# Retention layer with gated feed-forward, two sequences per core

A Trainium2 kernel in raw Bass for eight cores, and a series of changes to it. Each change is traced through the code, then its result is given.

Each core handles two sequences of 2048 tokens: it normalises rows into `xn`, transposes them into `xnT`, and projects Q, K, V and gate values per head in blocks of 512 tokens. While block bi is projected, `Ret.slot` runs most of the retention steps of the block before it: `scores`, `upd`, `out` and `gate` on chunks of 128 tokens. A feed-forward pass follows with `wgu` and `wd_sb`, and `tile_out` combines it with the attention output and the input rows. Work is recorded per engine in a `Lane` and replayed in order, and tokens of a semaphore and a count order the engines and the DMAs. Weight buffers, the four `ring` banks and the paired buffers are reused, guarded by tokens such as `w_use`, `ring_free`, `blk_free` and `xn_free`.

## The inputs

The reference program's inputs, by name, type and shape, before any split over the cores:

~~~text
L0_attn_x: float32 [16, 2048, 1024]
L0_attn_Wq: float32 [1024, 1024]
L0_attn_Wk: float32 [1024, 1024]
L0_attn_Wv: float32 [1024, 2048]
L0_attn_Wg: float32 [1024, 2048]
L0_attn_Wo: float32 [2048, 1024]
L0_attn_gn_weight: float32 [512]
L0_ffn_w_gate: int32 [3072, 1024]
L0_ffn_w_up: int32 [3072, 1024]
L0_ffn_w_down: int32 [1024, 3072]
~~~

## The kernel

This version passes the check below.

~~~python
import numpy as np
import ml_dtypes
import concourse.bass as bass
import concourse.mybir as mybir
from concourse.bass_utils import run_bass_kernel_spmd
BF = ml_dtypes.bfloat16
F32 = mybir.dt.float32
BF16 = mybir.dt.bfloat16
I32 = mybir.dt.int32
AF = mybir.ActivationFunctionType
ALU = mybir.AluOpType
NCORE = 8
SEQ = 2
T = 2048
D = 1024
H = 4
DV = 512
KC = D // 128
HID = 3072
HM = HID // 128
NB = 4
NCH = 16
EPS = 1e-5
Q127 = 1.0 / 127.0
SQRT2 = 1.4142135623730951
MAGIC = float(0x5F3759DF)
GAMMAS = [1.0 - 2.0 ** (-5.0 - h) for h in range(H)]
GC = [g ** 128 for g in GAMMAS]
class Sem:
    def __init__(self, nc, name):
        self.h = nc.alloc_semaphore(name)
        self.n = 0
class Lane:
    def __init__(self):
        self.q = []
        self.seen = {}
    def wait(self, *toks):
        for tok in toks:
            if tok is None:
                continue
            sem, v = tok
            if v <= 0 or self.seen.get(sem, 0) >= v:
                continue
            self.seen[sem] = v
            self.q.append((None, sem, v))
    def do(self, fn, sem=None, k=1):
        self.q.append((fn, sem, k))
        if sem is None:
            return None
        sem.n += k
        return (sem, sem.n)
    def replay(self, eng):
        for fn, sem, k in self.q:
            if fn is None:
                eng.wait_ge(sem.h, k)
            else:
                ins = fn(eng)
                if sem is not None:
                    ins.then_inc(sem.h, k)
def _host_consts():
    f = np.arange(128, dtype=np.float64)
    inv_freq = 1.0 / (10000.0 ** (2.0 * f / 256.0))
    ang = np.outer(inv_freq, np.arange(T, dtype=np.float64))
    cosb = np.cos(ang).astype(BF)
    sinb = np.sin(ang).astype(BF)
    j = np.arange(128)
    idm = np.zeros((128, 256), dtype=np.float64)
    idm[:, 0:128] = np.eye(128)
    idm[:, 128:256] = (j[None, :] >= j[:, None])
    sml = np.zeros((128, 8), dtype=np.float64)
    for h in range(H):
        sml[:, h] = GAMMAS[h] ** (127.0 - j)
        c = GAMMAS[h] ** (j + 1.0) / 16.0
        sml[:, 4 + h] = 1024.0 * EPS / (c * c)
    return cosb, sinb, idm.astype(BF), sml.astype(np.float32)
def build_nc():
    nc = bass.Bass("TRN2", target_bir_lowering=False)
    DT = nc.dram_tensor
    x_d = DT("x", [SEQ * T, D], F32, kind="ExternalInput")
    wq_d = DT("wq", [H, 128, 2048], F32, kind="ExternalInput")
    wk_d = DT("wk", [H, 128, 2048], F32, kind="ExternalInput")
    wv_d = DT("wv", [H, 128, 4096], F32, kind="ExternalInput")
    wg_d = DT("wgt", [H, 128, 4096], F32, kind="ExternalInput")
    wo_d = DT("wo", [128, 16 * D], F32, kind="ExternalInput")
    gn_d = DT("gn", [128, 4], F32, kind="ExternalInput")
    fgw_d = DT("fgw", [HM, 128, D], I32, kind="ExternalInput")
    fuw_d = DT("fuw", [HM, 128, D], I32, kind="ExternalInput")
    fdw_d = DT("fdw", [128, HM * D], I32, kind="ExternalInput")
    cos_d = DT("cosb", [128, T], BF16, kind="ExternalInput")
    sin_d = DT("sinb", [128, T], BF16, kind="ExternalInput")
    idm_d = DT("idm", [128, 256], BF16, kind="ExternalInput")
    sml_d = DT("sml", [128, 8], F32, kind="ExternalInput")
    wgu_bf = DT("wgu_bf", [HM, 128, 2048], BF16, kind="Internal")
    og_sp = DT("og_sp", [SEQ * NCH, 128, 2048], BF16, kind="Internal")
    out_d = DT("out", [SEQ * T, D], F32, kind="ExternalOutput")
    base = (nc.sbuf_base + 31) // 32 * 32
    room = (nc.sbuf_usable_end - base) // 32 * 32
    nc.alloc_sbuf_tensor("arena", [128, room // 2], BF16)
    pos = [base]
    def at(name, cols, dt, offset):
        return nc.alloc_sbuf_tensor_at(name, [128, cols], dt, offset=offset)
    def take(nbytes):
        o = pos[0]
        pos[0] += (nbytes + 31) // 32 * 32
        assert pos[0] <= base + room, (pos[0], base + room)
        return o
    def new(name, cols, dt):
        return at(name, cols, dt, take(cols * (4 if dt == F32 else 2)))
    cos_sb = new("cos_sb", T, BF16)
    sin_sb = new("sin_sb", T, BF16)
    idm_sb = new("idm_sb", 256, BF16)
    sml_sb = new("sml_sb", 8, F32)
    gn_sb = new("gn_sb", 4, F32)
    ss_sb = new("ss_sb", 4, F32)
    st_sb = new("st_sb", 2 * 12, F32)
    mv_sb = new("mv_sb", 2 * 2, F32)
    nl_sb = new("nl_sb", 2 * 4, F32)
    nr_sb = new("nr_sb", 4 * 4, F32)
    xnT = new("xnT", KC * T, BF16)
    o_wo = take(32768)
    wo_sb = at("wo_sb", 16 * D, BF16, o_wo)
    xa = at("xa", 8 * D, F32, o_wo)
    r1 = take(24576)
    wgu = at("wgu", 6 * 2048, BF16, r1)
    r2 = take(49152)
    wd_sb = at("wd_sb", HM * D, BF16, r2)
    WB = []
    for nm, o in (("A", r1), ("B", r2), ("C", r2 + 24576)):
        WB.append((at("wq" + nm, 2048, BF16, o), at("wk" + nm, 2048, BF16, o + 4096),
                   at("wv" + nm, 4096, BF16, o + 8192), at("wg" + nm, 4096, BF16, o + 16384)))
    r3 = take(24576)
    hT = at("hT", HM * 512, BF16, r3)
    BL = []
    for i in range(2):
        o = r3 + 12288 * i
        BL.append((at(f"qT{i}", 1024, BF16, o), at(f"kT{i}", 1024, BF16, o + 2048),
                   at(f"vt{i}", 2048, BF16, o + 4096), at(f"gg{i}", 2048, BF16, o + 8192)))
    z1 = take(8192)
    ogl = at("ogl", 2 * 2048, BF16, z1)
    Sb = [at("S0", 1024, BF16, z1), at("S1", 1024, BF16, z1 + 2048)]
    eraw = at("eraw", 2 * 1024, BF16, z1 + 4096)
    z2 = take(8192)
    ropeA = at("ropeA", 1024, BF16, z2)
    ropeB = at("ropeB", 1024, BF16, z2 + 2048)
    og = at("og", 4 * 512, BF16, z2 + 4096)
    z3 = take(4096)
    ktok = at("ktok", 2 * 1024, BF16, z3)
    ox = [at("ox0", D, F32, z3), at("ox1", D, F32, z2), at("ox2", D, F32, z2 + 4096)]
    z4 = take(4096)
    g2 = at("g2", D, F32, z4)
    atm = at("atm", 2 * 128, BF16, z4)
    dump = at("dump", 512, BF16, z4 + 512)
    st0 = at("st0", 4 * 12, F32, z4 + 1536)
    mv0 = at("mv0", 4 * 2, F32, z4 + 1536 + 256)
    nl0 = at("nl0", 20, F32, z4 + 1536 + 320)
    sg = new("sg", 3 * 512, BF16)
    xl = new("xl", 2 * D, F32)
    xn = new("xn", 2 * D, BF16)
    ring = [nc.alloc_psum_tensor(f"R{i}", [128, 512], F32) for i in range(4)]
    OA = nc.alloc_psum_tensor("OA", [128, 1024], F32)
    U = nc.alloc_psum_tensor("U", [128, 1024], F32)
    S = {n: Sem(nc, n) for n in (
        "pe act dve poolc const gn wo0 wgH "
        "xl0 xl1 xa0 xa1 xa2 xa3 xa4 xa5 xa6 xa7 ox0 ox1 ox2 st0 st1 st2 "
        "ogs0 ogs1 ogs2 ogs3 kt0 kt1 xt0 xt1 xt2 xt3 ogl0 ogl1 cs0 cs1 cs2 cs3 "
        "wgu0 wgu1 wgu2 wgu3 wgu4 wgu5 wdb wdc pc0 pc1 pc2 pc3 "
        "wqA wkA wvA wgA wqB wkB wvB wgB wqC wkC wvC wgC").split()}
    PE, ACT, DVE, POOL, SP = Lane(), Lane(), Lane(), Lane(), Lane()
    sPE, sACT, sDVE, sPC = S["pe"], S["act"], S["dve"], S["poolc"]
    def dma(lane, sem, out, in_):
        return lane.do(lambda e: e.dma_start(out=out, in_=in_), sem, 16)
    def dma_t(sem, out, in_):
        return SP.do(lambda e: e.dma_start_transpose(out=out, in_=in_), sem, 16)
    ring_free = [None] * 4
    ring_i = [0]
    free = {"U": None, ("O", 0): None, ("O", 1): None}
    g2_free = [None]
    w_tok = {}
    w_use = [None] * 3
    w_half = [None]
    xn_tok = {}
    xl_tok, xl_free = [None] * 2, [None] * 2
    xn_free = [None] * 2
    blk_free = [dict(q=None, k=None, v=None, g=None) for _ in range(2)]
    rope_tok, v_tok, g_tok = {}, {}, {}
    rope_last = [None]
    ox_tok, ox_free = [None] * 3, [None] * 3
    kt_tok, kt_free = {}, [None] * 2
    eraw_free = [None] * 2
    t_const = [None]
    gn_tok = [None]
    def consts():
        for o_, i_ in ((idm_sb, idm_d), (sml_sb, sml_d)):
            t_const[0] = dma(SP, S["const"], o_[:, :], i_[:, :])
    def gn_load():
        gn_tok[0] = dma(SP, S["gn"], gn_sb[:, :], gn_d[:, :])
    cs_tok = [None] * NB
    def cs_load(n):
        for o_, i_ in ((cos_sb, cos_d), (sin_sb, sin_d)):
            cs_tok[n] = dma(SP, S[f"cs{n}"], o_[:, n * 512:(n + 1) * 512], i_[:, n * 512:(n + 1) * 512])
    def rsqrt16(lane, sem, tok, v, y, a, z):
        lane.wait(tok)
        t = lane.do(lambda e: e.tensor_scalar(out=y.bitcast(I32), in0=v.bitcast(I32), scalar1=-0.5,
                                              scalar2=MAGIC, op0=ALU.mult, op1=ALU.add), sem)
        for p, q, c in ((y, z, -3.0), (z, y, -12.0)):
            lane.wait(t)
            t = lane.do(lambda e, p=p: e.tensor_scalar(out=a, in0=p, scalar1=p, scalar2=v,
                                                       op0=ALU.mult, op1=ALU.mult), sem)
            lane.wait(t)
            t = lane.do(lambda e, p=p, q=q, c=c: e.tensor_scalar(out=q, in0=a, scalar1=c, scalar2=p,
                                                                 op0=ALU.add, op1=ALU.mult), sem)
        return t
    def ln_load(s, t):
        b = t % 2
        SP.wait(xl_free[b])
        row = s * T + t * 128
        xl_tok[b] = dma(SP, S[f"xl{b}"], xl[:, b * D:(b + 1) * D], x_d[row:row + 128, :])
    def ln_norm(s, t):
        b = t % 2
        xs = xl[:, b * D:(b + 1) * D]
        DVE.wait(xl_tok[b])
        DVE.do(lambda e: e.bn_stats(out=st_sb[:, b * 12:b * 12 + 6], in_=xs[:, 0:512]))
        t0 = DVE.do(lambda e: e.bn_stats(out=st_sb[:, b * 12 + 6:b * 12 + 12], in_=xs[:, 512:1024]), sDVE)
        DVE.wait(t0)
        t1 = DVE.do(lambda e: e.bn_aggr(out=mv_sb[:, b * 2:b * 2 + 2], in_=st_sb[:, b * 12:b * 12 + 12]), sDVE)
        DVE.wait(t1)
        v_ = nl_sb[:, b * 4:b * 4 + 1]
        t2 = DVE.do(lambda e: e.tensor_scalar(out=v_, in0=mv_sb[:, b * 2 + 1:b * 2 + 2],
                                              scalar1=256.0, scalar2=256.0 * EPS, op0=ALU.mult, op1=ALU.add), sDVE)
        t2 = rsqrt16(DVE, sDVE, t2, v_, nl_sb[:, b * 4 + 1:b * 4 + 2], nl_sb[:, b * 4 + 2:b * 4 + 3],
                     nl_sb[:, b * 4 + 3:b * 4 + 4])
        DVE.wait(t2, xn_free[b])
        t3 = DVE.do(lambda e: e.tensor_scalar(out=xn[:, b * D:(b + 1) * D], in0=xs,
                                              scalar1=mv_sb[:, b * 2:b * 2 + 1],
                                              scalar2=nl_sb[:, b * 4 + 1:b * 4 + 2],
                                              op0=ALU.subtract, op1=ALU.mult), sDVE)
        xl_free[b] = t3
        return t3
    xa_tok, xa_free = [None] * 8, [None] * 8
    def xa_load(t):
        q = t % 8
        SP.wait(xa_free[q])
        xa_tok[q] = dma(SP, S[f"xa{q}"], xa[:, q * D:(q + 1) * D], x_d[t * 128:(t + 1) * 128, :])
    st_last = [None] * 4
    def ln0_stats(t):
        c = t % 4
        xs = xa[:, (t % 8) * D:(t % 8 + 1) * D]
        DVE.wait(xa_tok[t % 8], st_last[c])
        DVE.do(lambda e: e.bn_stats(out=st0[:, c * 12:c * 12 + 6], in_=xs[:, 0:512]))
        t0 = DVE.do(lambda e: e.bn_stats(out=st0[:, c * 12 + 6:c * 12 + 12], in_=xs[:, 512:1024]), sDVE)
        DVE.wait(t0)
        st_last[c] = DVE.do(lambda e: e.bn_aggr(out=mv0[:, c * 2:c * 2 + 2],
                                                in_=st0[:, c * 12:c * 12 + 12]), sDVE)
    def ln0_chain(c0, m):
        v, y, z, a, nb = (nl0[:, o + c0:o + c0 + m] for o in (0, 4, 8, 12, 16))
        mv = mv0[:, 2 * c0:2 * (c0 + m)].rearrange("p (t w) -> p w t", w=2)
        DVE.wait(st_last[c0 + m - 1])
        t = DVE.do(lambda e: e.tensor_scalar(out=v, in0=mv[:, 1, :], scalar1=256.0, scalar2=256.0 * EPS,
                                             op0=ALU.mult, op1=ALU.add), sDVE)
        DVE.wait(t)
        t = DVE.do(lambda e: e.tensor_scalar(out=y.bitcast(I32), in0=v.bitcast(I32), scalar1=-0.5,
                                             scalar2=MAGIC, op0=ALU.mult, op1=ALU.add), sDVE)
        for p, q, k in ((y, z, -3.0), (z, y, -12.0)):
            DVE.wait(t)
            t = DVE.do(lambda e, p=p: e.tensor_mul(out=a, in0=p, in1=p), sDVE)
            DVE.wait(t)
            t = DVE.do(lambda e: e.tensor_mul(out=a, in0=a, in1=v), sDVE)
            DVE.wait(t)
            t = DVE.do(lambda e, p=p, q=q, k=k: e.scalar_tensor_tensor(out=q, in0=a, scalar=k, in1=p,
                                                                       op0=ALU.add, op1=ALU.mult), sDVE)
        DVE.wait(t)
        return DVE.do(lambda e: e.scalar_tensor_tensor(out=nb, in0=mv[:, 0, :], scalar=-1.0, in1=y,
                                                       op0=ALU.mult, op1=ALU.mult), sDVE)
    def ln0_apply(t, t_chain, act):
        c, b = t % 4, t % 2
        xs = xa[:, (t % 8) * D:(t % 8 + 1) * D]
        dst = xn[:, b * D:(b + 1) * D]
        if not act:
            DVE.wait(t_chain, xn_free[b])
            tok = DVE.do(lambda e: e.tensor_scalar(out=dst, in0=xs, scalar1=mv0[:, c * 2:c * 2 + 1],
                                                   scalar2=nl0[:, 4 + c:5 + c],
                                                   op0=ALU.subtract, op1=ALU.mult), sDVE)
        else:
            ACT.wait(t_chain, xn_free[b])
            tok = ACT.do(lambda e: e.activation(out=dst, in_=xs, func=AF.Identity, scale=nl0[:, 4 + c:5 + c],
                                                bias=nl0[:, 16 + c:17 + c]), sACT)
        xa_free[t % 8] = tok
        st_last[c] = tok
        return tok
    def ln_trans_pe(t, t_norm):
        b = t % 2
        r = ring_i[0] % 4
        ring_i[0] += 1
        X = ring[r][:, :].bitcast(BF16)
        PE.wait(t_const[0], t_norm, ring_free[r])
        def tr(e):
            for k in range(KC):
                ins = e.transpose(X[:, k * 128:(k + 1) * 128],
                                  xn[:, b * D + k * 128:b * D + (k + 1) * 128], idm_sb[:, 0:128])
            return ins
        t_pe = PE.do(tr, sPE)
        xn_free[b] = t_pe
        ACT.wait(t_pe)
        dst = xnT[:, :].rearrange("p (k t) -> p k t", k=KC)[:, :, t * 128:(t + 1) * 128]
        src = X.rearrange("p (k t) -> p k t", k=KC)
        ring_free[r] = ACT.do(lambda e: e.copy(out=dst, in_=src), sACT)
        xn_tok[(0, t)] = ring_free[r]
    def ln_trans(s, t, t_norm, t_room=None):
        b = t % 2
        SP.wait(t_norm, t_room)
        dst = xnT[:, :].rearrange("p (k t) -> p k t", k=KC)[:, :, t * 128:(t + 1) * 128]
        xn_tok[(s, t)] = xn_free[b] = dma_t(S[f"xt{t % 4}"], dst, xn[:, b * D:(b + 1) * D])
    def group(mm, *toks):
        r = ring_i[0] % 4
        ring_i[0] += 1
        PE.wait(ring_free[r], *toks)
        def go(e):
            for k in range(KC):
                l, m = mm(k)
                ins = e.matmul(ring[r][:, :], l, m, start=(k == 0), stop=(k == KC - 1))
            return ins
        return r, PE.do(go, sPE)
    def g_qk(s, bi, which, d):
        h, n = bi // 4, bi % 4
        wi = (0, 1, 2, 1)[h]
        w = WB[wi][which]
        r, tok = group(lambda k: (w[:, k * 256 + d * 128:k * 256 + (d + 1) * 128],
                                  xnT[:, k * T + n * 512:k * T + (n + 1) * 512]),
                       w_tok[(s, h, which)], *(xn_tok[(s, 4 * n + u)] for u in range(4)))
        e0 = which * 1024 + d * 512
        ACT.wait(tok, eraw_free[which])
        t_ev = ACT.do(lambda e: e.copy(out=eraw[:, e0:e0 + 512], in_=ring[r][:, :]), sACT)
        ring_free[r] = t_ev
        if d == 1:
            rope(s, bi, which, t_ev)
    def rope(s, bi, which, t_ev):
        n, sl = bi % 4, bi % 2
        er = eraw[:, which * 1024:(which + 1) * 1024].rearrange("p (d t) -> p d t", d=2)
        c_ = cos_sb[:, n * 512:(n + 1) * 512].unsqueeze(1).to_broadcast([128, 2, 512])
        s_ = sin_sb[:, n * 512:(n + 1) * 512].unsqueeze(1).to_broadcast([128, 2, 512])
        A3 = ropeA[:, :].rearrange("p (d t) -> p d t", d=2)
        B3 = ropeB[:, :].rearrange("p (d t) -> p d t", d=2)
        dst = BL[sl][which]
        DVE.wait(cs_tok[n], t_ev, rope_last[0])
        DVE.do(lambda e: e.tensor_mul(out=A3, in0=er, in1=c_))
        t1 = DVE.do(lambda e: e.tensor_mul(out=B3, in0=er, in1=s_), sDVE)
        eraw_free[which] = t1
        DVE.wait(t1, blk_free[sl]["q" if which == 0 else "k"])
        DVE.do(lambda e: e.tensor_sub(out=dst[:, 0:512], in0=ropeA[:, 0:512], in1=ropeB[:, 512:1024]))
        rope_tok[(s, bi, which)] = DVE.do(
            lambda e: e.tensor_add(out=dst[:, 512:1024], in0=ropeA[:, 512:1024], in1=ropeB[:, 0:512]), sDVE)
        rope_last[0] = rope_tok[(s, bi, which)]
        if which == 1:
            SP.wait(rope_last[0], kt_free[sl], ox_free[0])
            kt_tok[(s, bi)] = dma_t(S[f"kt{sl}"], ktok[:, sl * 1024:(sl + 1) * 1024].rearrange("p (c t) -> p c t", c=8),
                                    dst[:, :])
    def g_vg(s, bi, which, cc):
        h, n, sl = bi // 4, bi % 4, bi % 2
        wi = (0, 1, 2, 1)[h]
        w = WB[wi][which]
        t0 = n * 512 + cc * 128
        r, tok = group(lambda k: (xnT[:, k * T + t0:k * T + t0 + 128], w[:, k * 512:(k + 1) * 512]),
                       w_tok[(s, h, which)], w_half[0] if which == 3 else None, xn_tok[(s, 4 * n + cc)])
        dst = BL[sl][which][:, cc * 512:(cc + 1) * 512]
        if which == 2:
            ACT.wait(t_const[0], tok, blk_free[sl]["v"])
            t_ev = ACT.do(lambda e: e.activation(out=dst, in_=ring[r][:, :], func=AF.Identity,
                                                 scale=sml_sb[:, h:h + 1]), sACT)
            v_tok[(s, bi, cc)] = t_ev
        else:
            ACT.wait(tok, blk_free[sl]["g"])
            t_ev = ACT.do(lambda e: e.activation(out=dst, in_=ring[r][:, :], func=AF.Silu), sACT)
            g_tok[(s, bi, cc)] = t_ev
        ring_free[r] = t_ev
        if which == 3 and cc == 3:
            w_use[wi] = tok
    def proj(s, bi, g):
        if g < 4:
            g_qk(s, bi, g // 2, g % 2)
        else:
            g_vg(s, bi, 2 if g < 8 else 3, g % 4)
    class Ret:
        def __init__(self, s):
            self.s = s
            self.m, self.u, self.o, self.st, self.sq, self.og, self.r = ({} for _ in range(7))
            self.store = [None] * 4
            self.og_room = ox_free[2]
        def where(self, i):
            h, c = i // 16, i % 16
            bi = h * 4 + c // 4
            return h, c, bi, c % 4, bi % 2
        def scores(self, i):
            h, c, bi, cc, sl = self.where(i)
            qT, kT = BL[sl][0], BL[sl][1]
            r = ring_i[0] % 4
            ring_i[0] += 1
            PE.wait(rope_tok[(self.s, bi, 0)], rope_tok[(self.s, bi, 1)], ring_free[r])
            def sc(e):
                for d in range(2):
                    o = d * 512 + cc * 128
                    ins = e.matmul(ring[r][:, 0:128], kT[:, o:o + 128], qT[:, o:o + 128],
                                   start=(d == 0), stop=(d == 1))
                return ins
            t_at = PE.do(sc, sPE)
            DVE.wait(t_const[0], t_at, self.o.get(i - 2), g2_free[0])
            a = (i % 2) * 128
            self.m[i] = DVE.do(lambda e: e.scalar_tensor_tensor(
                out=atm[:, a:a + 128], in0=ring[r][:, 0:128], scalar=float(1.0 / GC[h]),
                in1=idm_sb[:, 128:256], op0=ALU.mult, op1=ALU.mult), sDVE)
            ring_free[r] = self.m[i]
        def upd(self, i):
            h, c, bi, cc, sl = self.where(i)
            if c == 15:
                return
            vt = BL[sl][2]
            b = sl * 1024 + cc * 128
            PE.wait(kt_tok[(self.s, bi)], v_tok[(self.s, bi, cc)], free["U"])
            def um(e):
                for d in range(2):
                    ins = e.matmul(U[:, d * 512:(d + 1) * 512], ktok[:, b + d * 512:b + d * 512 + 128],
                                   vt[:, cc * 512:(cc + 1) * 512], start=True, stop=True)
                return ins
            self.u[i] = PE.do(um, sPE)
            if cc == 3 or c == 14:
                kt_free[sl] = self.u[i]
            DVE.wait(self.u[i], self.o.get(i - 1))
            dst, src = Sb[(c + 1) % 2], Sb[c % 2]
            if c == 0:
                self.st[i + 1] = DVE.do(lambda e: e.tensor_copy(out=dst[:, :], in_=U[:, :]), sDVE)
            else:
                DVE.wait(self.st[i])
                self.st[i + 1] = DVE.do(lambda e: e.scalar_tensor_tensor(
                    out=dst[:, :], in0=src[:, :], scalar=float(GC[h]), in1=U[:, :],
                    op0=ALU.mult, op1=ALU.add), sDVE)
            free["U"] = self.st[i + 1]
        def out(self, i):
            h, c, bi, cc, sl = self.where(i)
            qT, vt = BL[sl][0], BL[sl][2]
            a = (i % 2) * 128
            ob = (i % 2) * 512
            PE.wait(self.m[i], v_tok[(self.s, bi, cc)], free["O", i % 2])
            if c > 0:
                PE.wait(self.st[i])
            def om(e):
                ins = e.matmul(OA[:, ob:ob + 512], atm[:, a:a + 128], vt[:, cc * 512:(cc + 1) * 512],
                               start=True, stop=(c == 0))
                if c > 0:
                    for d in range(2):
                        o = d * 512 + cc * 128
                        ins = e.matmul(OA[:, ob:ob + 512], qT[:, o:o + 128],
                                       Sb[c % 2][:, d * 512:(d + 1) * 512], start=False, stop=(d == 1))
                return ins
            self.o[i] = PE.do(om, sPE)
            ACT.wait(self.o[i], self.og.get(i - 4), self.sq.get(i - 1), g2_free[0])
            self.sq[i] = ACT.do(lambda e: e.activation(
                out=dump[:, :], in_=OA[:, ob:ob + 512], func=AF.Square, scale=SQRT2,
                accum_out=ss_sb[:, i % 4:i % 4 + 1]), sACT)
            q = i % 4
            POOL.wait(t_const[0], self.sq[i], self.og.get(i - 4))
            v_ = nr_sb[:, 4 * q:4 * q + 1]
            t = POOL.do(lambda e: e.tensor_scalar(
                out=v_, in0=ss_sb[:, q:q + 1], scalar1=sml_sb[:, 4 + h:5 + h], scalar2=None,
                op0=ALU.add), sPC)
            self.r[i] = rsqrt16(POOL, sPC, t, v_, nr_sb[:, 4 * q + 1:4 * q + 2],
                                nr_sb[:, 4 * q + 2:4 * q + 3], nr_sb[:, 4 * q + 3:4 * q + 4])
            if cc == 3:
                for w in "qkv":
                    blk_free[sl][w] = self.o[i]
            for f in paced.get((self.s, i), ()):
                f()
        def gate(self, i):
            h, c, bi, cc, sl = self.where(i)
            gg = BL[sl][3]
            q = i % 4
            DVE.wait(self.r[i], g_tok[(self.s, bi, cc)], self.store[i % 4], self.og_room)
            b, ob = (i % 4) * 512, (i % 2) * 512
            self.og[i] = DVE.do(lambda e: e.scalar_tensor_tensor(
                out=og[:, b:b + 512], in0=OA[:, ob:ob + 512], scalar=nr_sb[:, 4 * q + 1:4 * q + 2],
                in1=gg[:, cc * 512:(cc + 1) * 512], op0=ALU.mult, op1=ALU.mult), sDVE)
            free["O", i % 2] = self.og[i]
            if cc == 3:
                blk_free[sl]["g"] = self.og[i]
            SP.wait(self.og[i])
            self.store[i % 4] = dma(SP, S[f"ogs{i % 4}"], og_sp[self.s * NCH + c, :, h * 512:(h + 1) * 512],
                                    og[:, b:b + 512])
        def slot(self, j):
            i, part = j // 3, j % 3
            if part == 0:
                if 0 <= i < 64:
                    self.upd(i)
            elif part == 1:
                if 0 <= i + 1 < 64:
                    self.scores(i + 1)
                if 0 <= i - 1 < 64:
                    self.gate(i - 1)
            else:
                if 0 <= i < 64:
                    self.out(i)
    w_src = ((wq_d, "wq"), (wk_d, "wk"), (wv_d, "wv"), (wg_d, "wg"))
    def w_load(s, h, which, j):
        wi = (0, 1, 2, 1)[h]
        src, p = w_src[which]
        POOL.wait(w_use[wi])
        first = (s, h, which) == (0, 0, 3) and j < 2
        w_tok[(s, h, which)] = dma(POOL, S["wgH" if first else p + "ABC"[wi]], WB[wi][which][:, j * 1024:(j + 1) * 1024],
                                   src[h, :, j * 1024:(j + 1) * 1024])
    def w_pieces(s, h):
        return [(s, h, w, j) for w in ((2, 0, 1, 3) if (s, h) == (0, 0) else (0, 1, 2, 3)) for j in range(4 if w > 1 else 2)]
    pc_tok = [None] * 4
    def precast(m, up):
        q = m // 6
        pc_tok[q] = dma(POOL, S[f"pc{q}"], wgu_bf[m, :, up * 1024:(up + 1) * 1024], (fgw_d, fuw_d)[up][m, :, :])
    wo_tok = [None]
    def wo_load(k):
        POOL.wait(*xa_free)
        wo_tok[0] = dma(POOL, S["wo0"], wo_sb[:, k * D:(k + 1) * D], wo_d[:, k * D:(k + 1) * D])
    def wo_scale():
        POOL.wait(wo_tok[0], gn_tok[0])
        for k in range(16):
            wo_tok[0] = POOL.do(lambda e, k=k: e.tensor_scalar(
                out=wo_sb[:, k * D:(k + 1) * D], in0=wo_sb[:, k * D:(k + 1) * D],
                scalar1=gn_sb[:, k % 4:k % 4 + 1], scalar2=2.0, op0=ALU.mult, op1=ALU.mult), sPC)
    def wd_load(m):
        up = m // 12
        POOL.wait(w_use[1 + up])
        wd_tok[up] = dma(POOL, S["wdc" if up else "wdb"], wd_sb[:, m * D:(m + 1) * D], fdw_d[:, m * D:(m + 1) * D])
    paced = {}
    def pace(s, first, last, fns):
        for n, f in enumerate(fns):
            paced.setdefault((s, first + n * (last - first + 1) // len(fns)), []).append(f)
    for s_ in range(SEQ):
        for h_, first, last in ((1, 0, 7), (2, 16, 23), (3, 30, 37)):
            pace(s_, first, last, [lambda a=a: w_load(*a) for a in w_pieces(s_, h_)])
        pace(s_, 46, 61, [lambda m=m: wd_load(m) for m in range(12, 24)])
    pieces = [lambda m=m, up=up: precast(m, up) for m in range(HM) for up in range(2)]
    pace(0, 8, 15, pieces[0:16])
    pace(0, 24, 29, pieces[16:28])
    pace(0, 30, 37, pieces[28:32])
    pace(0, 38, 45, [lambda k=k: wo_load(k) for k in range(16)])
    pace(0, 46, 61, pieces[32:48])
    wgu_tok = [None] * 6
    wgu_free = [None] * 6
    wd_tok = {}
    h_tok = {}
    sg_free = [None] * 3
    f_last = [None]
    n_wgu = [0]
    def wgu_load(m):
        q = n_wgu[0] % 6
        n_wgu[0] += 1
        SP.wait(wgu_free[q], pc_tok[m // 6])
        wgu_tok[q] = dma(SP, S[f"wgu{q}"], wgu[:, q * 2048:(q + 1) * 2048], wgu_bf[m, :, :])
    def gate_up(s, b, m, up):
        q = m % 6
        w0 = q * 2048 + up * 1024
        r, tok = group(lambda k: (wgu[:, w0 + k * 128:w0 + (k + 1) * 128],
                                  xnT[:, k * T + b * 512:k * T + (b + 1) * 512]),
                       wgu_tok[q])
        g0 = (m % 3) * 512
        if not up:
            ACT.wait(tok, sg_free[m % 3])
            t_ev = ACT.do(lambda e: e.activation(out=sg[:, g0:g0 + 512], in_=ring[r][:, :],
                                                 func=AF.Silu, scale=Q127), sACT)
            ring_free[r] = t_ev
            h_tok["g", m] = t_ev
        else:
            wgu_free[q] = tok
            DVE.wait(tok, h_tok["g", m], f_last[0])
            if b == 0:
                DVE.wait(*(blk_free[m // 12][w] for w in "qkvg"))
            t_ev = DVE.do(lambda e: e.tensor_mul(out=hT[:, m * 512:(m + 1) * 512], in0=sg[:, g0:g0 + 512],
                                                 in1=ring[r][:, :]), sDVE)
            ring_free[r] = t_ev
            sg_free[m % 3] = t_ev
            h_tok[m] = t_ev
        return tok
    ogl_tok, ogl_free = [None] * 2, [None] * 2
    def ogl_load(s, t, ret):
        q = t % 2
        SP.wait(ogl_free[q], *ret.store)
        ogl_tok[q] = dma_t(S[f"ogl{q}"], ogl[:, q * 2048:(q + 1) * 2048].rearrange("p (c t) -> p c t", c=16),
                           og_sp[s * NCH + t, :, :])
    def ox_load(s, t):
        q = t % 3
        row = s * T + t * 128
        SP.wait(ox_free[q])
        ox_tok[q] = dma(SP, S[f"ox{q}"], ox[q][:, :], x_d[row:row + 128, :])
    def tile_out(s, b, tt):
        t = b * 4 + tt
        PE.wait(free["U"], wd_tok[0], wd_tok[1])
        n_last = [None]
        def fm(e, k):
            for n in range(2):
                ins = e.matmul(U[:, n * 512:(n + 1) * 512],
                               hT[:, k * 512 + tt * 128:k * 512 + (tt + 1) * 128],
                               wd_sb[:, k * D + n * 512:k * D + (n + 1) * 512],
                               start=(k == 0), stop=(k == HM - 1))
            return ins
        for k in range(HM):
            PE.wait(h_tok[k])
            n_last[0] = PE.do(lambda e, k=k: fm(e, k), sPE if k == HM - 1 else None)
        t_f = n_last[0]
        f_last[0] = t_f
        ACT.wait(t_f, g2_free[0])
        t_g = ACT.do(lambda e: e.activation(out=g2[:, :], in_=U[:, :], func=AF.Silu,
                                            scale=Q127 * Q127), sACT)
        free["U"] = t_g
        PE.wait(ogl_tok[t % 2], wo_tok[0], free["O", 0], free["O", 1])
        def sm(e):
            for k in range(16):
                for n in range(2):
                    ins = e.matmul(OA[:, n * 512:(n + 1) * 512],
                                   ogl[:, (t % 2) * 2048 + k * 128:(t % 2) * 2048 + (k + 1) * 128],
                                   wo_sb[:, k * D + n * 512:k * D + (n + 1) * 512],
                                   start=(k == 0), stop=(k == 15))
            return ins
        t_s = PE.do(sm, sPE)
        ogl_free[t % 2] = t_s
        DVE.wait(t_s, t_g)
        t_m = DVE.do(lambda e: e.tensor_mul(out=g2[:, :], in0=g2[:, :], in1=OA[:, :]), sDVE)
        free["O", 0] = free["O", 1] = t_m
        DVE.wait(t_m, ox_tok[t % 3])
        t_a = DVE.do(lambda e: e.tensor_add(out=ox[t % 3][:, :], in0=ox[t % 3][:, :], in1=g2[:, :]), sDVE)
        g2_free[0] = t_a
        SP.wait(t_a)
        row = s * T + t * 128
        ox_free[t % 3] = dma(SP, S[f"st{t % 3}"], out_d[row:row + 128, :], ox[t % 3][:, :])
        return t_f, t_s
    def warm(n):
        PE.wait(t_const[0])
        for _ in range(n):
            PE.do(lambda e: e.matmul(ring[3][:, 0:256], idm_sb[:, 0:128], idm_sb[:, :], start=True, stop=True))
    def order(s, bi):
        if s == 0 and bi < 2:
            return (4, 5, 6, 7, 0, 1, 2, 3, 8, 9, 10, 11)
        if s == 0 and bi < 4:
            return (4, 5, 0, 1, 2, 3, 6, 7, 8, 9, 10, 11)
        return range(12)
    ln_tok = {}
    def ln0_pair(t):
        ln0_stats(t)
        ln0_stats(t + 1)
        t_c = ln0_chain(t % 4, 2)
        for u in range(2):
            ln_tok[t + u] = ln0_apply(t + u, t_c, u == 1)
    xa_load(0)
    xa_load(1)
    consts()
    xa_load(2)
    xa_load(3)
    cs_load(0)
    POOL.wait(xa_tok[0])
    for a_ in w_pieces(0, 0):
        w_load(*a_)
        if a_[2:] == (3, 1):
            w_half[0] = w_tok[(0, 0, 3)]
    ACT.wait(t_const[0])
    ACT.do(lambda e: e.activation(out=dump[:, 0:128], in_=idm_sb[:, 0:128], func=AF.Silu))
    warm(32)
    ln0_pair(0)
    ln_trans_pe(0, ln_tok[0])
    ln_trans_pe(1, ln_tok[1])
    warm(16)
    ln0_pair(2)
    SP.wait(w_half[0])
    for t in range(4, 8):
        xa_load(t)
    cs_load(1)
    for t in range(8, 12):
        xa_load(t)
    gn_load()
    def ln0_step(bi, n):
        t = 4 * (bi + 1)
        if bi == 0:
            if n in (1, 2):
                ln_trans_pe(n + 1, ln_tok[n + 1])
            elif n > 9:
                u = t + 2 * (n - 10)
                ln0_pair(u)
                ln_trans(0, u, ln_tok[u])
                ln_trans(0, u + 1, ln_tok[u + 1])
        elif n == 0:
            cs_load(bi + 1)
        elif n < 5:
            ln0_stats(t + n - 1)
        elif n == 6:
            ln_tok["c"] = ln0_chain(0, 4)
        elif n in (7, 9):
            for u in (t + n - 7, t + n - 6):
                ln_trans(0, u, ln0_apply(u, ln_tok["c"], True))
                if u + 4 < NCH:
                    xa_load(u + 4)
    for s in range(SEQ):
        ret = Ret(s)
        for bi in range(16):
            for n, g in enumerate(order(s, bi)):
                ret.slot((bi - 1) * 12 + n)
                proj(s, bi, g)
                if s == 0 and bi < 3:
                    ln0_step(bi, n)
            if bi >= 10:
                if bi == 10:
                    for q in range(6):
                        wgu_free[q] = w_use[0]
                    n_wgu[0] = 0
                wgu_load(bi - 10)
        for b in range(NB):
            for m in range(HM):
                for up in range(2):
                    if b == 0:
                        ret.slot(180 + 2 * m + up)
                    gu_last = gate_up(s, b, m, up)
                if m + 6 < HM:
                    wgu_load(m + 6)
                if b == 0 and 1 <= m < 13:
                    POOL.wait(h_tok["g", m])
                    wd_load(m - 1)
                if s == 0 and b == 0 and m == 13:
                    wo_scale()
                if m == 18:
                    if b == 0:
                        ogl_free[0] = ogl_free[1] = ret.o[63]
                        SP.wait(rope_tok[(s, 15, 0)], rope_tok[(s, 15, 1)], *ret.store)
                    ogl_load(s, 4 * b, ret)
                    ogl_load(s, 4 * b + 1, ret)
                    ox_load(s, 4 * b)
                    if s + 1 < SEQ:
                        if b == 0:
                            ln_load(s + 1, 0)
                            ln_load(s + 1, 1)
            if b < NB - 1:
                for m in range(6):
                    wgu_load(m)
            elif s + 1 < SEQ:
                w_use[0] = wgu_free[5]
                for a_ in w_pieces(s + 1, 0):
                    w_load(*a_)
            for tt in range(4):
                t = 4 * b + tt
                if tt < 3:
                    ox_load(s, t + 1)
                t_f, t_s = tile_out(s, b, tt)
                if tt < 2:
                    ogl_load(s, t + 2, ret)
                if s + 1 < SEQ:
                    ln_trans(s + 1, t, ln_norm(s + 1, t), gu_last)
                    if t + 2 < NCH:
                        ln_load(s + 1, t + 2)
        if s + 1 < SEQ:
            for i in range(2):
                blk_free[i] = dict(q=f_last[0], k=f_last[0], v=f_last[0], g=f_last[0])
            eraw_free[0] = eraw_free[1] = t_s
            w_use[1] = w_use[2] = f_last[0]
            DVE.wait(ox_free[1])
    SP.wait(*ox_free)
    with nc.Block() as blk:
        @blk.sync
        def _(e):
            SP.replay(e)
        @blk.tensor
        def _(e):
            PE.replay(e)
        @blk.scalar
        def _(e):
            ACT.replay(e)
        @blk.vector
        def _(e):
            DVE.replay(e)
        @blk.gpsimd
        def _(e):
            POOL.replay(e)
    return nc
_NC_CACHE = None
def kernel(L0_attn_x, L0_attn_Wq, L0_attn_Wk, L0_attn_Wv, L0_attn_Wg,
           L0_attn_Wo, L0_attn_gn_weight, L0_ffn_w_gate, L0_ffn_w_up,
           L0_ffn_w_down):
    global _NC_CACHE
    f32 = lambda a: np.asarray(a, dtype=np.float32)
    i32 = lambda a: np.asarray(a, dtype=np.int32)
    C = np.ascontiguousarray
    x = f32(L0_attn_x)
    def heads(w, n):
        return C(f32(w).reshape(KC, 128, H, n).transpose(2, 1, 0, 3).reshape(H, 128, KC * n))
    wq, wk = heads(L0_attn_Wq, 256), heads(L0_attn_Wk, 256)
    wv, wg = heads(L0_attn_Wv, 512), heads(L0_attn_Wg, 512)
    wo = C(f32(L0_attn_Wo).reshape(16, 128, D).transpose(1, 0, 2).reshape(128, 16 * D))
    gn = C(f32(L0_attn_gn_weight).reshape(4, 128).T)
    def ffn(w):
        return C(i32(w).reshape(HM, 128, KC, 128).transpose(0, 3, 2, 1).reshape(HM, 128, D))
    fgw, fuw = ffn(L0_ffn_w_gate), ffn(L0_ffn_w_up)
    fdw = C(i32(L0_ffn_w_down).T.reshape(HM, 128, D).transpose(1, 0, 2).reshape(128, HM * D))
    cosb, sinb, idm, sml = _host_consts()
    if _NC_CACHE is None:
        _NC_CACHE = build_nc()
    nc = _NC_CACHE
    in_maps = []
    for c in range(NCORE):
        in_maps.append({
            "x": C(x[c * SEQ:(c + 1) * SEQ].reshape(SEQ * T, D)),
            "wq": wq, "wk": wk, "wv": wv, "wgt": wg, "wo": wo, "gn": gn,
            "fgw": fgw, "fuw": fuw, "fdw": fdw,
            "cosb": cosb, "sinb": sinb, "idm": idm, "sml": sml,
        })
    res = run_bass_kernel_spmd(nc, in_maps, core_ids=list(range(NCORE)))
    outs = [r["out"].reshape(SEQ, T, D) for r in res.results]
    return np.concatenate(outs, axis=0)
~~~

## The check

Each version is built for the chip and then run in the instruction-level simulator with its race detector on. The run must end, and the outputs must be finite and agree with the reference within bounds. A version can fail by a data race (a PSUM bank conflict among them), a semaphore race, a deadlock, NaN or inf, wrong values, a read of memory that it has not written, or a refusal by the build. The simulator fills memory that was never written with NaN and refuses most reads of bytes that still belong to an earlier tile.

## Change 1, to the kernel above

~~~diff
--- before.py
+++ after.py
@@ -630,12 +630,6 @@
         PE.wait(t_const[0])
         for _ in range(n):
             PE.do(lambda e: e.matmul(ring[3][:, 0:256], idm_sb[:, 0:128], idm_sb[:, :], start=True, stop=True))
-    def order(s, bi):
-        if s == 0 and bi < 2:
-            return (4, 5, 6, 7, 0, 1, 2, 3, 8, 9, 10, 11)
-        if s == 0 and bi < 4:
-            return (4, 5, 0, 1, 2, 3, 6, 7, 8, 9, 10, 11)
-        return range(12)
     ln_tok = {}
     def ln0_pair(t):
         ln0_stats(t)
@@ -693,7 +687,7 @@
     for s in range(SEQ):
         ret = Ret(s)
         for bi in range(16):
-            for n, g in enumerate(order(s, bi)):
+            for n, g in enumerate((4, 5, 6, 7, 0, 1, 2, 3, 8, 9, 10, 11) if s == 0 and bi < 4 else range(12)):
                 ret.slot((bi - 1) * 12 + n)
                 proj(s, bi, g)
                 if s == 0 and bi < 3:
~~~

The change removes `order` and gives the first four blocks of sequence 0 one projection order, so in blocks 2 and 3 V groups 6 and 7 now precede the Q and K groups. Two things are to be checked: whether `xn_tok` and `blk_free[sl]["v"]` still guard the earlier V groups, and whether `rope` has recorded both `rope_tok` entries before `scores` takes a block's first chunk.

`ln0_step(1, n)` prepares tiles 8 to 11 and `ln0_step(2, n)` tiles 12 to 15. Both call `ln_trans` at n = 7 and n = 9, so blocks 2 and 3 find their four `xn_tok` entries recorded one block earlier. `group` waits for `xn_tok[(s, 4 * n + cc)]` before its matmuls, so groups 6 and 7, now at positions 2 and 3, each wait for their own tile.

The V buffer of block bi was last read by chunk 4(bi-2)+3. Its `out` runs at j = 12(bi-2)+11, position 11 of block bi-1, and stores `blk_free[sl]["v"]` there. ACT waits for that `pe` count before writing, and the count includes the increments of the earlier `upd` matmuls. The V buffer is guarded.

`rope` runs when d is 1, for groups 1 and 3, which stand at positions 5 and 7. A block's first chunk reaches `scores(i + 1)` at j = 12(bi-1)+10, position 10. Both `rope_tok` entries exist by then, and PE waits for both.

Verdict: it passes the check.

Result: the version passed the check.

## Change 2, on top of change 1

~~~diff
--- before.py
+++ after.py
@@ -360,7 +360,7 @@
         w = WB[wi][which]
         t0 = n * 512 + cc * 128
         r, tok = group(lambda k: (xnT[:, k * T + t0:k * T + t0 + 128], w[:, k * 512:(k + 1) * 512]),
-                       w_tok[(s, h, which)], w_half[0] if which == 3 else None, xn_tok[(s, 4 * n + cc)])
+                       w_tok[(s, h, which)], xn_tok[(s, 4 * n + cc)])
         dst = BL[sl][which][:, cc * 512:(cc + 1) * 512]
         if which == 2:
             ACT.wait(t_const[0], tok, blk_free[sl]["v"])
~~~

The change drops `w_half[0]` from the tokens that `g_vg` passes to `group`, leaving `w_tok[(s, h, which)]` and `xn_tok`. Two things are to be checked: whether the two pieces counted on `wgH` have landed before the first gate matmul reads them, and whether `wgu_load`, which reuses that memory, is still ordered after those two pieces.

The first gate weight arrives in four pieces on the Pool queue, j = 0 to 3. Pieces 0 and 1 raise `wgH` to 32, pieces 2 and 3 raise `wgA` to 32, and of these two semaphores PE now waits only for `wgA`, at 32. Each piece spans 128 partitions and so uses all 16 SDMA engines. The Trainium skill, page "DMA: Bandwidth & Descriptors", states that each engine consumes descriptors in ring order and that its semaphore increment lands only after every earlier write from that engine. A count of 32 from two DMAs needs both increments of all 16 engines, and each stands behind that engine's writes for pieces 0 and 1. All four pieces have landed when the gate matmul starts.

Pieces 0 and 1 fill 4096 bytes at `r1` + 16384, which is slot 4 of `wgu`. `wgu_free[q] = w_use[0]` makes `wgu_load` wait for block 3's last gate group, a PE count reached after the `wgA` wait. SP also still executes `SP.wait(w_half[0])`, the full `wgH` count of 32, at startup. The reuse stays ordered.

Verdict: it passes the check.

Result: the version passed the check.

## Change 3, on top of change 1

~~~diff
--- before.py
+++ after.py
@@ -647,7 +647,7 @@
     for a_ in w_pieces(0, 0):
         w_load(*a_)
         if a_[2:] == (3, 1):
-            w_half[0] = w_tok[(0, 0, 3)]
+            t_half = w_tok[(0, 0, 3)]
     ACT.wait(t_const[0])
     ACT.do(lambda e: e.activation(out=dump[:, 0:128], in_=idm_sb[:, 0:128], func=AF.Silu))
     warm(32)
~~~

The change stores the token of the second gate-weight piece in a new name, `t_half`, so `w_half[0]` keeps its initial `None`. Two things are to be checked: whether the gate matmuls in `g_vg` are ordered after both `wgH` loads, and whether the `xa_load` calls after `SP.wait(w_half[0])` write only `xa` slots that are free without that wait.

`w_half[0]` stays `None`, and `Lane.wait` skips `None`, so neither PE nor SP waits on `wgH`. PE still waits for `w_tok[(0, 0, 3)]`, which is `wgA` at 32, raised by pieces 2 and 3. Pool issues pieces 0 and 1 ahead of them, all over 128 partitions and 16 engines. By the Trainium skill, page "DMA: Bandwidth & Descriptors", an engine takes descriptors in ring order and its increment lands only after all its earlier writes. Reaching 32 takes two increments from every engine, each behind that engine's share of pieces 0 and 1, so the gate matmuls read complete weights. The later `wgu_load` into those bytes waits for `w_use[0]`, a PE count past that wait.

`xa_load(4)` to `xa_load(7)` write slots 4 to 7 for the first time, with `xa_free` still `None`. `xa` starts at `o_wo`, outside the weight buffers at `r1`. `xa_load(8)` to `xa_load(11)` reuse slots 0 to 3 and wait for the `xa_free` tokens set by `ln0_apply(0)` to `ln0_apply(3)`. `SP.wait(w_half[0])` guarded none of these slots.

Verdict: it passes the check.

Result: the version passed the check.

## Change 4, on top of change 1

~~~diff
--- before.py
+++ after.py
@@ -501,8 +501,7 @@
         wi = (0, 1, 2, 1)[h]
         src, p = w_src[which]
         POOL.wait(w_use[wi])
-        first = (s, h, which) == (0, 0, 3) and j < 2
-        w_tok[(s, h, which)] = dma(POOL, S["wgH" if first else p + "ABC"[wi]], WB[wi][which][:, j * 1024:(j + 1) * 1024],
+        w_tok[(s, h, which)] = dma(POOL, S[p + "ABC"[wi]], WB[wi][which][:, j * 1024:(j + 1) * 1024],
                                    src[h, :, j * 1024:(j + 1) * 1024])
     def w_pieces(s, h):
         return [(s, h, w, j) for w in ((2, 0, 1, 3) if (s, h) == (0, 0) else (0, 1, 2, 3)) for j in range(4 if w > 1 else 2)]
~~~

The change counts all four pieces of the first gate weight on `wgA`, so `wgH` is no longer incremented and `w_half[0]` becomes a `wgA` token at 32. Two things are to be checked: whether `SP.wait(w_half[0])` waits for a well-defined count while later pieces increment `wgA`, and whether the PE wait in `g_vg` covers all four pieces.

`w_pieces(0, 0)` makes Pool issue the gate weight as four DMAs, and each now adds 16 to `wgA`: 16, 32, 48, 64. `w_half[0]` is taken after j = 1, so it holds `wgA` at 32. `POOL.wait(w_use[wi])` sees `None`, so no wait separates the pieces and all four can be in flight when SP reaches `SP.wait(w_half[0])`. The Trainium skill, page "DMA: Bandwidth & Descriptors", says that each of the 16 engines posts its own increment and finishes independently. Eight engines done with all four pieces give 8 × 4 = 32 while the other eight have posted nothing. The wait can therefore pass on increments of j = 2 and j = 3 before pieces 0 and 1 are complete, which is a semaphore race.

In `g_vg`, PE waits for `w_tok[(s, h, which)]`, now 64, ahead of `w_half[0]`; `seen` then drops the token at 32. All four pieces are covered there.

No data is at stake here, since the loads that SP issues right behind the wait write fresh buffers or `xa` slots guarded by `xa_free`. The check rejects the ambiguous wait at 32 itself.

Verdict: it fails with a semaphore race.

Result: the version failed with a semaphore race.

~~~text
SemaphoreRace: SP (I-110) waits for semaphore $155 wgA >= 32, which can be met by Pool (I-16879) (incremented it to 16), Pool (I-16880) (incremented it to 32) and also by Pool (I-16881) (incremented it to 48), Pool (I-16882) (incremented it to 64): on hardware the wait may pass after either.
~~~
